# A change to a kernel

A Trainium2 kernel in raw Bass. Each change is traced through the code before it is run; then its result is given, and at the end why.

## The inputs

The reference program's inputs, by name, type and shape:

~~~text
L0_attn_a_x: float32 [16, 256, 128]
L0_attn_a_A_log: float32 [4, 64]
L0_attn_a_Dp: float32 [4, 128]
L0_attn_a_W_in: float32 [4, 512, 128]
L0_attn_a_b_in: float32 [4, 512]
L0_attn_a_W_xp: float32 [4, 64, 256]
L0_attn_a_b_xp: float32 [4, 64]
L0_attn_a_W_dt: float32 [4, 128, 256]
L0_attn_a_b_dt: float32 [4, 128]
L0_attn_a_W_out: float32 [4, 128, 256]
L0_attn_a_b_out: float32 [4, 128]
L0_attn_a_W_qkv: float32 [4, 384, 128]
L0_attn_a_b_qkv: float32 [4, 384]
L0_attn_a_W_ao: float32 [4, 128, 128]
L0_attn_a_b_ao: float32 [4, 128]
L0_attn_a_g1: float32 [4, 128]
L0_attn_a_be1: float32 [4, 128]
L0_attn_a_g2: float32 [4, 128]
L0_attn_a_be2: float32 [4, 128]
L0_attn_a_W_f1: float32 [4, 512, 128]
L0_attn_a_b_f1: float32 [4, 512]
L0_attn_a_W_f2: float32 [4, 128, 512]
L0_attn_a_b_f2: float32 [4, 128]
L0_attn_b_Wq: float32 [128, 128]
L0_attn_b_bq: float32 [128]
L0_attn_b_Wk: float32 [128, 128]
L0_attn_b_bk: float32 [128]
L0_attn_b_Wv: float32 [128, 128]
L0_attn_b_bv: float32 [128]
L0_attn_b_Wo: float32 [128, 128]
L0_attn_b_bo: float32 [128]
L0_attn_b_sample_idx: int32 [35]
L0_ffn_router_w: float32 [128, 16]
L0_ffn_expert_bias: float32 [16]
L0_ffn_shared_w1: float32 [1, 128, 512]
L0_ffn_shared_w2: float32 [1, 128, 512]
L0_ffn_shared_w3: float32 [1, 512, 128]
L0_ffn_routed_w1: float32 [16, 128, 128]
L0_ffn_routed_w2: float32 [16, 128, 128]
L0_ffn_routed_w3: float32 [16, 128, 128]
~~~

## The kernel

This version passes the check below. Parts that the changes do not touch are left out, as marked.

~~~python
from contextlib import ExitStack
import concourse.bass as bass
from concourse import mybir
F32 = mybir.dt.float32
F32R = mybir.dt.float32r
I32 = mybir.dt.int32
ALU = mybir.AluOpType
ACT = mybir.ActivationFunctionType
AX = mybir.AxisListType
ds = bass.ds
P = 128
BATCH, SEQ, D = 16, 256, 128
# ... lines 13 to 25 left out
GROUPS = 4
ORDER = [2, 3, 0, 1, 6, 7, 4, 5, 10, 11, 8, 9, 14, 15, 12, 13]
MW = {}
for _name, _n in (("win", 2 * DI), ("wdt", 2 * D), ("wout", 2 * D), ("b_in", 4), ("b_dt", 1), ("b_xp", 1),
                  ("b_out", 1), ("Dp", 1), ("A_log", 1), ("wf1", DF), ("wf2", DF), ("g1", 1), ("be1", 1), ("g2", 1),
                  ("be2", 1), ("b_f1", 4), ("b_f2", 1)):
    MW[_name] = (sum(n for _, n in MW.values()), _n)
MCOLS = sum(n for _, n in MW.values())
MSPLIT = MW["wf1"][0]
TW = {}
for _name, _n in (("wq", D), ("wk", D), ("wv", D), ("wo", 2 * D), ("bvb", D), ("bq", 1), ("bk", 1), ("bo", 1),
                  ("bv", 2)):
    TW[_name] = (sum(n for _, n in TW.values()), _n)
TCOLS = sum(n for _, n in TW.values())
GW = {}
for _name, _n in (("w3", BLOCKS * D), ("router", EXPERTS), ("ebias", EXPERTS)):
    GW[_name] = (sum(n for _, n in GW.values()), _n)
GCOLS = sum(n for _, n in GW.values())
def build_program(nc, x_d, mw_d, xp_d, tw_d, w12_d, gw_d, idx_d, out_d):
    ctx = ExitStack()
    with ctx:
# ... lines 47 to 140 left out
        before = at("before", [P, ntile], where=w)
# ... lines 142 to 165 left out
        hvx = [at(f"hvx{r}", [P, 2, 4, 4, 32], where=w) for r in range(4)]
# ... lines 167 to 169 left out
        hpt = at("hpt", [P, 4, 4, 2, SEQ], where=w)
# ... lines 171 to 198 left out
        ps = ctx.enter_context(nc.psum_tensor("ps", [P, 8, CH], F32))
# ... lines 200 to 313 left out
        hd_q = counter("hd_q", 2)
# ... lines 315 to 323 left out
        hd_mt = counter("hd_mt")
        hd_mx = counter("hd_mx", 32)
        hd_sc = counter("hd_sc", 8)
        hd_exp = counter("hd_exp", 8)
        hd_vp = counter("hd_vp")
        hd_v = counter("hd_v")
        hd_pv = counter("hd_pv", 4)
        hd_raw = counter("hd_raw")
        hd_sel = counter("hd_sel")
        hd_ln = counter("hd_ln")
# ... lines 334 to 336 left out
        hd_ao = counter("hd_ao")
# ... lines 338 to 350 left out
        def nth(s, c, k=0):
            n = counted[s.name][1]
            return n * c + (n * CREDIT + k + 1)
# ... lines 354 to 368 left out
        def sequences(eng, step, last):
            step(0, 0, 0, first=True)
# ... lines 371 to 377 left out
        def heads(eng, step, last):
            step(0, 0, first=True)
# ... lines 380 to 384 left out
            step(15, 3, n1=False, n2=False, n3=False)
# ... lines 386 to 390 left out
        def _(sp):
            for c in range(NC):
                sp.dma_start(res[:, c * CH:(c + 1) * CH], x_d[:, c * CH:(c + 1) * CH]).then_inc(load_x[c], 16)
            for s, n in counted.values():
# ... lines 395 to 412 left out
            def attention(e, probsparse):
# ... lines 414 to 419 left out
                def spill_qk(b, third, r, first=False):
                    B = e * BATCH + b
                    if not first:
# ... lines 423 to 441 left out
                def step(b, third, r, nxt=True, proj=True, first=False):
# ... lines 443 to 446 left out
                    if probsparse and not first:
# ... lines 448 to 452 left out
                for b in (0, 1):
                    spill_qk(b, 0, b, first=b == 0)
# ... lines 455 to 457 left out
            def head_attention(l):
# ... lines 459 to 466 left out
                def scatter(b, r):
                    B = l * BATCH + b
                    sp.wait_ge(hd_spill, every(hd_spill, B))
                    sp.wait_ge(hd_sc, nth(hd_sc, B - 4, 7))
                    rows = hqk_d.rearrange("g d t a j n -> g (d t) a j n")
                    for g in range(GROUPS):
                        sp.dma_start(hqk[r][32 * g:32 * g + 24].bitcast(F32), rows[g]).then_inc(hd_scat, 16)
                def send_max(b, r):
                    B = l * BATCH + b
                    sp.wait_ge(hd_mt, nth(hd_mt, B))
# ... lines 477 to 479 left out
                def step(b, r, first=False, n1=True, n2=True, n3=True):
                    if n3:
                        spill(b + 3)
                    if n1:
# ... lines 484 to 491 left out
            with sp.Fori(0, LAYERS) as l:
# ... lines 493 to 498 left out
                sp.wait_ge(hd_ao, every(hd_ao, l * BATCH + (BATCH - 1)))
# ... lines 500 to 520 left out
        def _(pe):
# ... lines 522 to 601 left out
                    def out(k):
                        C = l * NC + i * 4 + k
                        pe.wait_ge(m3_y, nth(m3_y, C))
                        pe.wait_ge(m3_res, nth(m3_res, C - 2))
                        for kb in range(2):
                            last = mm(ps[:, 6 + k % 2, :], M("wout", kb * P, P), y[:, k % 2, kb, :],
                                      start=kb == 0, stop=kb == 1)
                        last.then_inc(m3_out, 1)
# ... lines 610 to 651 left out
            def attention(e, probsparse, part="middle"):
# ... lines 653 to 676 left out
                def maxima(b, half, r):
                    B = e * BATCH + b
                    pe.wait_ge(at_max, nth(at_max, B, 8 * half + 7))
                    for qt in range(2):
                        last = nc.tensor.transpose(ps[0:8, 7, qt * P:(qt + 1) * P],
                                                   mxs[:, r, 8 * half:8 * half + 8, qt], ident[:])
                    last.then_inc(at_tp, 1)
                def scores(b, p, r):
# ... lines 685 to 688 left out
                    for hh_ in range(2):
                        h = 2 * p + hh_
                        for kt in range(2):
                            last = mm(ps[:, 2 + 2 * (p % 2) + hh_, kt * SEQ:(kt + 1) * SEQ],
                                      k4[r][0:98, h // 4, kt * P:(kt + 1) * P], qv[r][0:98, h, :],
                                      start=True, stop=True)
                    last.then_inc(at_sc, 1)
                def values(b, j, r):
                    B = e * BATCH + b
                    pe.wait_ge(at_exp, nth(at_exp, B, 2 * j + 1))
                    pe.wait_ge(at_oev, nth(at_oev, B, j - 1))
                    if j == 0:
                        pe.wait_ge(at_lo, nth(at_lo, B, 2))
                    for kt in range(2):
                        for g in range(4):
                            last = mm(ps[32 * g:32 * g + 32, 6, (j % 2) * SEQ:(j % 2 + 1) * SEQ],
                                      vx[r][:, kt, 4 * j + g, :], pt[:, j % 2, g, kt, :], start=kt == 0, stop=kt == 1)
                    last.then_inc(at_pv, 1)
# ... lines 707 to 721 left out
                def out(b):
                    pe.wait_ge(at_ob, nth(at_ob, e * BATCH + b))
                    mm(ps[:, 7, 0:SEQ], T("wo", 0, D), onT[:], start=True, stop=True).then_inc(at_aop, 1)
                def mean_v(b, r):
                    mm(ps[:, 7, SEQ:SEQ + 1], T("wv"), xsum[:, r:r + 1], start=True, stop=True).then_inc(at_vmp, 1)
                def step(b, third, r, nxt=True, proj=True, first=False):
                    B = e * BATCH + b
                    t, rn = third + (r + 1) // 3, (r + 1) % 3
                    for p in range(8):
# ... lines 731 to 736 left out
                        if p == 0:
                            pe.wait_ge(at_ao, nth(at_ao, B - 2))
                            if proj:
                                project_qk(b + 2)
                        if p == 1:
                            if not first:
                                values(b - 1, 3, (r + 2) % 3)
                            if proj:
                                pe.wait_ge(at_lo, nth(at_lo, B + 2, 1))
                            maxima(b, 1, r)
                        if p == 2:
                            values(b, 0, r)
                            if not first:
                                pe.wait_ge(at_ml, nth(at_ml, B, 1))
                                to_rows(b - 1, 0)
                        if p == 3 and not first:
                            to_rows(b - 1, 1)
                        if p == 4:
                            values(b, 1, r)
                            if proj:
                                if first:
                                    pe.wait_ge(at_ml, nth(at_ml, B, 1))
                                project_v(b + 2)
                        if p == 5:
                            if proj:
                                pe.wait_ge(at_lo, nth(at_lo, B + 2, 2))
                            else:
                                pe.wait_ge(at_ot, nth(at_ot, B - 1, 1))
                            if probsparse:
                                mean_v(b, r)
                            if nxt:
                                maxima(b + 1, 0, rn)
                        if p == 6:
                            values(b, 2, r)
                            if not first:
                                if nxt:
                                    pe.wait_ge(at_ml, nth(at_ml, B + 1, 0))
                                if probsparse:
                                    pe.wait_ge(at_vm, nth(at_vm, b))
                                to_columns(b - 1)
                        if p == 7 and not first:
                            out(b - 1)
                def last_rows():
                    pe.wait_ge(at_ao, nth(at_ao, e * BATCH + 14))
                    to_rows(15, 0)
                if part == "begin":
                    return [lambda: project_qk(0), lambda: project_v(0), lambda: project_qk(1), lambda: project_v(1)]
                if part == "end":
                    return [last_rows, lambda: to_rows(15, 1), lambda: to_columns(15), lambda: out(15)]
                def last():
                    values(15, 3, 0)
                pe.wait_ge(at_scat[0], scattered(e, 0, 0))
                for h in range(HEADS):
                    if h == HEADS // 2 + 2:
                        pe.wait_ge(at_lo, nth(at_lo, e * BATCH + 1, 2))
                        maxima(0, 0, 0)
                    rows(0, h, 0)
                sequences(pe, step, last)
            def head_attention(l, part="middle"):
                def project_qk(b):
                    B = l * BATCH + b
                    mm(ps[:, 7, 0:SEQ], T("wq"), xa[:, ds(b * SEQ, SEQ)], start=True, stop=True)
                    mm(ps[:, 7, SEQ:CH], T("wk"), xa[:, ds(b * SEQ, SEQ)], start=True, stop=True).then_inc(hd_qk, 1)
                def project_v(b):
                    pe.wait_ge(hd_xs, nth(hd_xs, l * BATCH + b))
                    for t in range(2):
                        last = mm(ps[:, 7, t * P:(t + 1) * P], hxs[:, t * P:(t + 1) * P], T("wv"),
                                  start=True, stop=True)
                    last.then_inc(hd_vp, 1)
                def row(o, r, qt):
                    j, g = ORDER[o] // 4, ORDER[o] % 4
                    return mm(ps[:, o % 2, qt * SEQ:(qt + 1) * SEQ],
                              hqk[r][32 * g:32 * g + 24, 0, j, qt * P:(qt + 1) * P],
                              hqk[r][32 * g:32 * g + 24, 1, j, :], start=True, stop=True)
                def rows(b, o, r):
                    pe.wait_ge(hd_max, nth(hd_max, l * BATCH + b, o - 2))
                    row(o, r, 0)
                    row(o, r, 1).then_inc(hd_am, 1)
                def score(s, r, kt):
                    j, g = s // 4, s % 4
# ... lines 817 to 834 stand in the diff
                        last = nc.tensor.transpose(ps[0:32, 7, qt * P:(qt + 1) * P],
                                                   hhl[:, qt].bitcast(F32).rearrange("p x h -> p (x h)"), ident[:])
                    last.then_inc(hd_tp, 1)
                def sums(b):
                    pe.wait_ge(hd_raw, nth(hd_raw, l * BATCH + b))
                    mm(ps[:, 7, :], spread[:], hraw[:].rearrange("p x n -> p (x n)"), start=True, stop=True)\
                        .then_inc(hd_sel, 1)
                def out(b):
                    pe.wait_ge(hd_on, nth(hd_on, l * BATCH + b))
                    for x in range(2):
                        last = mm(ps[:, 7, 0:SEQ], T("wo", x * D, D), hon[:, x, :], start=x == 0, stop=x == 1)
                    last.then_inc(hd_aop, 1)
                def value_bias():
                    for x in range(2):
                        last = mm(ps[:, 7, 0:1], T("wo", x * D, D), T("bv", x, 1), start=x == 0, stop=x == 1)
                    last.then_inc(hd_bp, 1)
# ... lines 851 to 862 stand in the diff
                            pe.wait_ge(hd_scat, every(hd_scat, B + 2))
                        ahead, o, ra = (1, 8 + 2 * p, (r + 1) % 4) if p < 4 else (2, 2 * p - 8, (r + 2) % 4)
                        both = n1 if p < 4 else n2
                        pe.wait_ge(hd_exp, nth(hd_exp, B, p - 2))
                        for u in range(2):
                            if both:
                                pe.wait_ge(hd_max, nth(hd_max, B + ahead, o + u - 2))
                                row(o + u, ra, 0)
                            score(2 * p + u, r, 0)
# ... lines 872 to 902 stand in the diff
                            elif n1:
                                pe.wait_ge(hd_v, nth(hd_v, B + 1))
# ... lines 905 to 920 stand in the diff
                    project_qk(0)
                def first_v():
                    pe.wait_ge(hd_q, nth(hd_q, l * BATCH, 1))
                    project_v(0)
                def second_qk():
                    pe.wait_ge(hd_v, nth(hd_v, l * BATCH))
                    project_qk(1)
                def third_qk():
                    pe.wait_ge(hd_q, nth(hd_q, l * BATCH + 1, 1))
                    pe.wait_ge(ln_aff, nth(ln_aff, l * (2 * NC) + 1))
                    project_qk(2)
                def last_sums():
                    pe.wait_ge(hd_ao, nth(hd_ao, l * BATCH + 14))
                    sums(15)
                def last_out():
                    pe.wait_ge(hd_ln, nth(hd_ln, l * BATCH + 15))
                    out(15)
                if part == "begin":
                    return [first_qk, first_v, second_qk, third_qk]
                if part == "end":
                    return [last_sums, last_out]
                pe.wait_ge(ln_aff, every(ln_aff, l * (2 * NC) + (NC - 1)))
                pe.wait_ge(hd_scat, every(hd_scat, l * BATCH))
                for o in range(HEADS):
                    if o == 8:
                        pe.wait_ge(hd_q, nth(hd_q, l * BATCH + 2, 1))
                        value_bias()
                    rows(0, o, 0)
                pe.wait_ge(hd_scat, every(hd_scat, l * BATCH + 1))
                for o in range(8):
                    if o == 2:
                        pe.wait_ge(hd_bo, nth(hd_bo, l))
                        maxima(0)
                    rows(1, o, 1)
                heads(pe, step, last)
            def all_of(steps):
                for step in steps:
                    step()
            def router(n, c):
                def step():
                    pe.wait_ge(ln_unit, nth(ln_unit, n * NC + c))
                    for t in range(4 * c, 4 * c + 4):
                        last = mm(ps[:, 6, t * EXPERTS:(t + 1) * EXPERTS], xa[:, t * P:(t + 1) * P], G("router"),
                                  start=True, stop=True)
                    if c == NC - 1:
                        last.then_inc(pe_step, 1)
                return step
            def routers(n):
                return {((c + 2) // 4, (c + 2) % 4): router(n, c) for c in range(NC - 2)}
            def gates(n):
                pe.wait_ge(gates_ready, n + 1)
                for c in range(NC):
                    for t in range(4):
                        last = nc.tensor.transpose(ps[0:EXPERTS, c, t * P:(t + 1) * P], sg[:, 4 * c + t, :], ident[:])
                    last.then_inc(gates_rows, 1)
            def experts(n):
                pe.wait_ge(gates_set, n + 1)
                pe.wait_ge(w3_set, n + 1)
                def up(c, u, k):
                    C = n * NC + c
                    s = k % 2
                    if k == 0:
                        pe.wait_ge(e_xl, nth(e_xl, C, n))
                    if k < 2:
                        pe.wait_ge(e_m, nth(e_m, C - 1, BLOCKS - 2 + k))
                    else:
                        pe.wait_ge(e_m, nth(e_m, C, k - 2))
                    for bank, wh, wl in ((0, w1h, w1l), (2, w2h, w2l)):
                        o = ps[:, bank + s, :]
                        mm(o, wh[:, k, :], xh[:, u, :], start=True, stop=False)
                        mm(o, wh[:, k, :], xl[:, u, :], start=False, stop=False)
                        last = mm(o, wl[:, k, :], xh[:, u, :], start=False, stop=True)
                        last.then_inc(e_h if bank == 0 else e_g, 1)
                        if bank == 0 and k >= SHARED:
                            mm(ps[:, 4 + s, :], esel[:, k - SHARED, :], gateT[:, ds(c * CH, CH)], start=True, stop=True)
                def down(c, u, k):
                    C = n * NC + c
                    pe.wait_ge(e_lo, nth(e_lo, C, k))
                    if k == 0:
                        pe.wait_ge(e_out, nth(e_out, C - 2))
# ... lines 1001 to 1044 left out
            with pe.Fori(0, LAYERS) as l:
# ... lines 1046 to 1057 left out
                norm(l * 2 + 2, xa, ready=lambda c: pe.wait_ge(hd_ao, nth(hd_ao, l * BATCH + c * 2 + 1)),
# ... lines 1059 to 1087 left out
        def _(act):
# ... lines 1089 to 1166 left out
            def attention(e, probsparse, part="middle"):
# ... lines 1168 to 1200 left out
                def step(b, third, r, nxt=True, proj=True, first=False):
                    for p in range(8):
                        if p == 7 and not first:
# ... lines 1204 to 1207 left out
                        if p == 1:
                            if not first:
# ... lines 1210 to 1223 left out
            def head_attention(l, part="middle"):
                def evac_qk(b):
# ... lines 1226 to 1228 left out
                    for a, bias in enumerate(("bq", "bk")):
                        A(hqk32[:, a, :], ps[:, 7, a * SEQ:(a + 1) * SEQ], ACT.Identity, bias=T(bias)).then_inc(hd_q, 1)
                def lay_v(b, r):
                    B = l * BATCH + b
                    act.wait_ge(hd_vp, nth(hd_vp, B))
                    A(hvx[r][:].rearrange("p t g j c -> p (t g j c)").rearrange("p (x c) -> p x c", c=64)
                      [:, :, 0:48].rearrange("p x (y c) -> p x y c", c=8)[:, :, 0:6:5, :],
                      ps[:, 7, 0:SEQ].rearrange("p (x y d) -> p x y d", y=2, d=DH), ACT.Copy).then_inc(hd_v, 1)
                def max_rows(b):
# ... lines 1238 to 1240 left out
                    A(hmt[:], ps[0:32, 7, 0:SEQ], ACT.Copy).then_inc(hd_mt, 1)
                def exps(b, p):
                    B = l * BATCH + b
                    j, g = p // 2, 2 * (p % 2)
                    act.wait_ge(hd_sc, nth(hd_sc, B, p))
                    act.wait_ge(hd_pv, nth(hd_pv, B - 1, j))
                    A(hpt[:, j, g:g + 2, :, :], ps[:, 2 + g:4 + g, :], ACT.Exp, scale=QSCALE).then_inc(hd_exp, 1)
                def raw(b):
                    B = l * BATCH + b
                    act.wait_ge(hd_pv, nth(hd_pv, B, 3))
                    act.wait_ge(hd_on, nth(hd_on, B - 1))
                    A(hraw[:].rearrange("p x n -> p (x n)"), ps[:, 6, :], ACT.Copy).then_inc(hd_raw, 1)
                def reciprocal(b):
# ... lines 1254 to 1256 left out
                    A(hrec[:].rearrange("p x n -> p (x n)"), ps[:, 7, :], ACT.Ln).then_inc(hd_ln, 1)
                    act.wait_ge(hd_ln, nth(hd_ln, B))
                    A(hrec[:], hrec[:], ACT.Exp, scale=-1.0).then_inc(hd_rec, 1)
                def step(b, r, first=False, n1=True, n2=True, n3=True):
                    for p in range(8):
                        exps(b, p)
                        if p == 0 and n1:
                            lay_v(b + 1, (r + 1) % 4)
                        if p == 1 and not first:
# ... lines 1266 to 1268 left out
                        if p == 4 and not first:
                            reciprocal(b - 1)
                        if p == 5 and n1:
# ... lines 1272 to 1366 left out
        def _(dve):
# ... lines 1368 to 1492 left out
            def attention(e, probsparse, part="middle"):
# ... lines 1494 to 1514 left out
                def maxima(b, h, r):
                    B = e * BATCH + b
                    dve.wait_ge(at_am, nth(at_am, B, h))
                    V.tensor_reduce(mxs[:, r, h, :], ps[:, h % 2, :].rearrange("p (t k) -> p t k", t=2), AX.X, ALU.max)\
                        .then_inc(at_max, 1)
# ... lines 1520 to 1541 left out
                def step(b, third, r, nxt=True, proj=True, first=False):
                    rn = (r + 1) % 3
                    for p in range(8):
                        if p == 0 and probsparse and proj:
                            sum_x(b + 2, (r + 2) % 3)
                        if nxt:
                            maxima(b + 1, 2 * p, rn)
                            maxima(b + 1, 2 * p + 1, rn)
# ... lines 1550 to 1554 left out
                        if p in (2, 3) and not first:
# ... lines 1556 to 1566 left out
                        if p == 6 and probsparse and not first:
                            select(b - 1, (r + 2) % 3)
                        if p == 7 and not first:
# ... lines 1570 to 1586 left out
                for h in range(HEADS):
                    if h == HEADS // 2 + 3:
                        minus_max_low(0, 0)
                    maxima(0, h, 0)
                sequences(dve, step, lambda: None)
            def head_attention(l, part="middle"):
                def maxima(b, o, r):
                    B = l * BATCH + b
                    j, g = ORDER[o] // 4, ORDER[o] % 4
                    dve.wait_ge(hd_am, nth(hd_am, B, o))
                    V.tensor_reduce(hmx[:, r, :, 4 * g + j], ps[:, o % 2, :].rearrange("p (t k) -> p t k", t=2), AX.X,
                                    ALU.max).then_inc(hd_max, 1)
# ... lines 1599 to 1606 left out
                def add_out(b):
                    B = l * BATCH + b
                    dve.wait_ge(hd_aop, nth(hd_aop, B))
                    V.scalar_tensor_tensor(xa[:, ds(b * SEQ, SEQ)], ps[:, 7, 0:SEQ], hbo[:],
                                           xa[:, ds(b * SEQ, SEQ)], ALU.add, ALU.add).then_inc(hd_ao, 1)
                def step(b, r, first=False, n1=True, n2=True, n3=True):
                    for p in range(8):
                        ahead, o, ra = (1, 8 + 2 * p, (r + 1) % 4) if p < 4 else (2, 2 * p - 8, (r + 2) % 4)
                        if n1 if p < 4 else n2:
                            maxima(b + ahead, o, ra)
                            maxima(b + ahead, o + 1, ra)
                        if p == 3 and n1:
                            minus_max(b + 1, (r + 1) % 4)
                        if p == 7 and not first:
# ... lines 1621 to 1623 left out
                for o in range(HEADS):
                    maxima(0, o, 0)
                minus_max(0, 0)
                for o in range(8):
                    maxima(1, o, 1)
# ... lines 1629 to 1793 left out
        def _(pool):
# ... lines 1795 to 1828 left out
            def clear_values(l):
                for r in range(4):
                    last = G_.memset(hvx[r][:], 0.0)
# ... lines 1832 to 1834 left out
                for r in range(4):
                    last = G_.memset(hvx[r][:].rearrange("p t g j c -> p (t g j c)").rearrange("p (x c) -> p x c", c=64)
                                     [:, :, 16:50:33], 1.0)
                last.then_inc(pool_step, 1)
            def head_attention(l):
# ... lines 1840 to 1844 left out
                def parts(b):
                    B = l * BATCH + b
                    pool.wait_ge(hd_q, nth(hd_q, B, 1))
# ... lines 1848 to 1861 left out
                def step(b, r, first=False, n1=True, n2=True, n3=True):
                    if n3:
                        parts(b + 3)
                    if not first:
# ... lines 1866 to 1901 left out
            columns = spread[:].rearrange("p (g m) -> p g m", g=GROUPS)
            for first, n, source in ((0, 8, 16), (8, 8, 17), (16, 16, 16)):
                t = columns[:, :, first:first + n]
                G_.affine_select(out=t, in_=t, compare_op=ALU.not_equal, fill=1.0, base=-source,
                                 pattern=[[-32, GROUPS], [0, n]], channel_multiplier=1)
# ... lines 1907 to 1917 left out
            with pool.Fori(0, LAYERS) as l:
# ... lines 1919 to 1927 left out
                pool.wait_ge(hd_ao, every(hd_ao, l * BATCH + (BATCH - 1)))
# ... lines 1929 to 2021 left out
~~~

## The check

Each version is built for the chip and then run in the instruction-level simulator with its race detector on. The run must end, and the outputs must be finite and agree with the reference within bounds. A version can fail by a data race, a semaphore race, a deadlock, NaN or inf, wrong values, a read of memory that it has not written, or a refusal by the build. The simulator fills memory that was never written with NaN and refuses most reads of bytes that still belong to an earlier tile. The race detector takes semaphore waits and drains, with what follows from them, as order. Queue order serves between TensorE's matmuls and transposes, except in the row-tile case below; on another engine it does not order a compute instruction's write after an earlier compute instruction's read, whatever the distance. It also counts as data races, when nothing orders them, two engines on one PSUM bank and 32-partition quadrant, reads included; two matmuls from different row tiles of one tiling mode into one bank and quadrant; and two Pool instructions in which different Q7 cores both read or both write the same 16 partitions, the cores being counted from each operand's start partition. A wait on an engine's compute instruction covers its earlier compute instructions. Most reads of SBUF or PSUM bytes last written under another tensor's name are refused, padding included.

## Change 1, to the kernel above

~~~diff
--- before.py
+++ after.py
@@ -817,18 +817,18 @@
                     return mm(ps[:, 2 + g, kt * SEQ:(kt + 1) * SEQ],
                               hqk[r][32 * g:32 * g + 26, 1, j, kt * P:(kt + 1) * P],
                               hqk[r][32 * g:32 * g + 26, 0, j, :], start=True, stop=True)
-                def values(b, j, kt, r):
+                def values(b, j, r):
                     B = l * BATCH + b
-                    if kt == 0:
-                        pe.wait_ge(hd_exp, nth(hd_exp, B, 2 * j + 1))
-                    if j == 0 and kt == 0:
+                    pe.wait_ge(hd_exp, nth(hd_exp, B, 2 * j + 1))
+                    if j == 0:
                         pe.wait_ge(hd_raw, nth(hd_raw, B - 1))
                         pe.wait_ge(hd_v, nth(hd_v, B))
-                    for g in range(GROUPS):
-                        last = mm(ps[32 * g:32 * g + 32, 6, (j // 2) * SEQ:(j // 2 + 1) * SEQ], hvx[r][:, kt, g, j, :],
-                                  hpt[:, j, g, kt, :], start=j % 2 + kt == 0, stop=j % 2 + kt == 2)
-                    if kt == 1:
-                        last.then_inc(hd_pv, 1)
+                    for kt in range(2):
+                        for g in range(GROUPS):
+                            last = mm(ps[32 * g:32 * g + 32, 6, (j // 2) * SEQ:(j // 2 + 1) * SEQ],
+                                      hvx[r][:, kt, g, j, :], hpt[:, j, g, kt, :],
+                                      start=j % 2 + kt == 0, stop=j % 2 + kt == 2)
+                    last.then_inc(hd_pv, 1)
                 def maxima(b):
                     pe.wait_ge(hd_mlo, nth(hd_mlo, l * BATCH + b))
                     for qt in range(2):
@@ -851,12 +851,6 @@
                 def step(b, r, first=False, n1=True, n2=True, n3=True):
                     B = l * BATCH + b
                     for p in range(8):
-                        if p == 7 and not first:
-                            if n1:
-                                pe.wait_ge(hd_mt, nth(hd_mt, B + 1))
-                            else:
-                                pe.wait_ge(hd_ln, nth(hd_ln, B - 1))
-                            out(b - 1)
                         if p == 0:
                             pe.wait_ge(hd_mx, every(hd_mx, B))
                         if p == 4 and n2:
@@ -872,31 +866,18 @@
                             if both:
                                 row(o + u, ra, 1).then_inc(hd_am, 1)
                             last = score(2 * p + u, r, 1)
-                            if u == 1:
-                                last.then_inc(hd_sc, 1)
-                            if u == 0 and p == 0 and not first:
-                                values(b - 1, 2, 1, (r + 3) % 4)
-                            if u == 0 and p == 1 and not first:
-                                values(b - 1, 3, 0, (r + 3) % 4)
-                            if u == 0 and p == 3:
-                                values(b, 0, 0, r)
-                            if u == 0 and p == 4:
-                                values(b, 0, 1, r)
-                            if u == 0 and p == 5:
-                                values(b, 1, 0, r)
-                            if u == 0 and p == 6:
-                                values(b, 1, 1, r)
-                            if u == 0 and p == 7:
-                                values(b, 2, 0, r)
+                        last.then_inc(hd_sc, 1)
                         if p == 0 and n1:
                             pe.wait_ge(hd_mt, nth(hd_mt, B))
-                            pe.wait_ge(hd_ao, nth(hd_ao, B - 2))
+                            pe.wait_ge(hd_ao, nth(hd_ao, B - 1))
                             project_v(b + 1)
                         if p == 1 and not first:
-                            values(b - 1, 3, 1, (r + 3) % 4)
+                            values(b - 1, 3, (r + 3) % 4)
                         if p == 2 and n3:
                             pe.wait_ge(hd_v, nth(hd_v, B + 1))
                             project_qk(b + 3)
+                        if p == 3:
+                            values(b, 0, r)
                         if p == 4 and not first:
                             if n3:
                                 pe.wait_ge(hd_q, nth(hd_q, B + 3, 1))
@@ -905,16 +886,24 @@
                             else:
                                 pe.wait_ge(hd_ao, nth(hd_ao, B - 2))
                             sums(b - 1)
-                        if p == 5 and n1:
-                            if first:
-                                pe.wait_ge(hd_q, nth(hd_q, B + 3, 1))
+                        if p == 5:
+                            values(b, 1, r)
+                            if n1:
+                                if first:
+                                    pe.wait_ge(hd_q, nth(hd_q, B + 3, 1))
+                                else:
+                                    pe.wait_ge(hd_ln, nth(hd_ln, B - 1))
+                                maxima(b + 1)
+                        if p == 6:
+                            values(b, 2, r)
+                        if p == 7 and not first:
+                            if n1:
+                                pe.wait_ge(hd_mt, nth(hd_mt, B + 1))
                             else:
                                 pe.wait_ge(hd_ln, nth(hd_ln, B - 1))
-                            maxima(b + 1)
+                            out(b - 1)
                 def last():
-                    values(15, 2, 1, 3)
-                    values(15, 3, 0, 3)
-                    values(15, 3, 1, 3)
+                    values(15, 3, 3)
                 def first_qk():
                     pe.wait_ge(m3_res, every(m3_res, l * NC + (NC - 1)))
                     pe.wait_ge(ln_aff, nth(ln_aff, l * (2 * NC)))
~~~

### Trace

1. Hunks in the diff's order.
   - `values` loses its `kt` argument. Both `kt` halves are now issued in one call into bank 6, with `hd_exp`, `hd_raw` and `hd_v` waited and `hd_pv` incremented once.
   - In PE `step`, `out(b - 1)` (bank 7, `hd_aop`) leaves the head of p == 7, together with its `hd_mt` or `hd_ln` wait.
   - The interleaved half calls after u == 0 go, and `hd_sc` is attached after the u loop.
   - The wait before `project_v(b + 1)` goes from `nth(hd_ao, B - 2)` to `nth(hd_ao, B - 1)`.
   - Whole `values` calls stand at p == 1 (j = 3 of b-1), p == 3 (j = 0), p == 5 (j = 1) and p == 6 (j = 2).
   - `out(b - 1)` stands at the end of p == 7.
   - `last` shrinks to `values(15, 3, 3)`.

2. `values` first. Do the start and stop flags still make one group per column half?
   - For j = 0: kt = 0 has start (0 + 0 == 0), kt = 1 has neither. For j = 1: kt = 0 has sum 1 and neither, kt = 1 has stop (sum 2).
   - j = 2 and 3 repeat this on columns 256 to 511.
   - Between j = 0 and j = 1 no other group opens in bank 6. The start of j = 2 clears the bits of the whole bank and quadrant, but the first column group is complete by then, and its data stays. The Trainium skill's PSUM page says that only bits are cleared.
   - The order kt outer, g inner gives each 32-partition quadrant its kt = 0 before its kt = 1. The sequence of sums per quadrant is that of the old code.

3. Do the `values` calls cover each j once, in order?
   - Step b issues j = 0, 1, 2 at p = 3, 5, 6. Step b+1 issues j = 3 at p = 1, with `(r + 3) % 4` as slot, which is r - 1.
   - `last` issues j = 3 for b = 15 with r = 3. That is four `hd_pv` increments per b, matching `counter("hd_pv", 4)`.

4. Can the moved `hd_exp` waits be met?
   - j = 0 at p = 3 needs `nth(hd_exp, B, 1)`, the exps of p = 0 and 1, whose scores went out at p = 0 and 1.
   - j = 1 at p = 5 needs exp index 3. j = 2 at p = 6 needs exp index 5, from the scores of p = 5, already issued.
   - j = 3 of b-1 at p = 1 needs index 7, from step b-1.
   - ACT's `exps(b, p)` waits `nth(hd_pv, B - 1, p // 2)`. Exps p = 0 to 5 need j at most 2 of b-1, issued in step b-1. Exps 6 and 7 need j = 3, issued at p = 1 of step b.
   - PE's own guard `nth(hd_exp, B, p - 2)` asks at p = 7 for exp 5, and `values` at p = 6 already waited for it. No cycle arises here.

5. `hd_raw` for `values(b, 0, r)` at p = 3: it asks for raw(b-1), which waits `nth(hd_pv, B - 1, 3)`, issued at p = 1, and `nth(hd_on, B - 2)`. The latter belongs to the previous image's chain, whose sums went out at p = 4 of step b-1. The old code met the same need at p = 3. The bank 6 write after ACT's read is closed by this wait, and j = 1, 2 follow it on PE.

6. `last.then_inc(hd_sc, 1)` after the u loop: `last` is score(2p + 1, r, 1), as before. PE matmuls complete in program order, so it covers the four score matmuls. `row` still increments `hd_am` per qt = 1.

7. The `hd_ao` wait. What does `nth(hd_ao, B - 1)` ask for?
   - `nth` returns `n * c + (n * CREDIT + k + 1)`. With n = 1 and k = 0 it is c + CREDIT + 1.
   - The item-c increment is in `add_out(b)`: `dve.wait_ge(hd_aop, nth(hd_aop, B))`, then `.then_inc(hd_ao, 1)`. So `nth(hd_ao, c)` means that `add_out` of image c has completed.
   - Past the initial credit, `hd_aop` is raised only by `last.then_inc(hd_aop, 1)` in PE `out(b)`.

8. First trip, l = 0, b = 0: `nth(hd_ao, -1)` = CREDIT. By the form of `nth`, that is the initial credit, so it passes. With `first=True`, step 0 issues no `out`. In later layers the same wait asks for image 15 of the layer before, sent by `last_out`.

9. Second trip, b = 1, B = 1, p = 0, with `n1` true.
   - The wait is now for CREDIT + 1, which needs `add_out(0)`, which needs `hd_aop` of image 0, that is `out(0)`.
   - Where is `out(0)` issued? Only `out(b - 1)` with b = 1, at p == 7 of this same `step`, and `last_out` handles image 15 alone.
   - PE issues in order and stands at p == 0, so p == 7 is never reached.
   - Could something else raise `hd_ao`? DVE's `add_out` is the printed producer. The surviving waits confirm the count: `last_sums` waits for item 14 after step 15, whose p == 7 sends `out(14)`; the p == 4 `else` branch of step b waits for `B - 2` before `sums(b - 1)`.
   - `out(0)` also needs `hd_on` of image 0, which follows `sums(0)` at p == 4 of step 1, again later on PE. The chain is circular twice over.
   - The old `B - 2` asked at b = 1 for item -1, and at b = 2 for item 0, from `out(0)` sent in step 1.

10. Would the engines drain elsewhere and free PE? ACT runs on until `lay_v(2)`, which waits `hd_vp` of image 2, the very `project_v` behind the stuck wait. DVE runs on until it needs `hd_am` rows that PE has not issued. SP and Pool hang on the counters downstream. Nobody can raise `hd_ao`.

11. The move of `out(b - 1)` to the end of p == 7: bank 7 was last written by `maxima(b + 1)` at p = 5, and `hd_mt` of B + 1 orders ACT's read of it before `out`. The next user of bank 7 is `project_v` at p = 0 of the following step, and `add_out(b - 1)` must have read it first. There `nth(hd_ao, B' - 2)` with B' = B + 1 would name exactly item b-1. The new `B' - 1` names item b, one too many, so the wait is stricter than any producer can satisfy.

12. Forecast: the flags, slots and bank reuse of the whole `values` calls hold. The `hd_ao` wait at b = 1, p = 0 in the first pass of head attention is certain on every schedule, and no race precedes it in the changed lines. The run should stop in a deadlock with PE waiting for `CREDIT + 1` on `hd_ao`.

Verdict before the run: it deadlocks (chance of passing: 3 in 100).

### Result

The version deadlocked.

~~~text
DeadlockException: Deadlock detected!
simulate(): machine quiescent with 7 timeline(s) still parked — deadlock:
  Core 0: PE waits for DVE, DVE waits for PE.
  The program has branches, so an instruction said to be still to come may never run.
  Core 0: PE is stuck at I-13961 (FusedRegOps, just before kernel.py:803): hd_ao (Sem239) is 4 and must be >= 5. DVE I-10049 (TensorScalarPtr, kernel.py:1599) would add 1, but comes 33 instructions after I-9970, where DVE is stuck; 7 more instructions would add to it.
  Core 0: DVE is stuck at I-9970 (TensorReduce, kernel.py:1586): hd_am (Sem221) is 106 and must be >= 107. PE I-1406 (Matmult, kernel.py:808) adds 1 on each pass of its loop, and PE is stuck in that loop at I-13961; 127 more instructions would add to it.
  Core 0: SP is stuck at I-13884 (FusedRegOps, just before kernel.py:465): hd_parts (Sem218) is 8 and must be >= 9. PL I-12956 (TensorTensor, kernel.py:1844) adds 1 on each pass of its loop, and PL is stuck in that loop at I-14278; 7 more instructions would add to it.
  Core 0: PL is stuck at I-14278 (FusedRegOps, just before kernel.py:1839): hd_q (Sem216) is 16 and must be >= 18. ACT I-6862 (Activation, kernel.py:1219) adds 1 on each pass of its loop, and ACT is stuck in that loop at I-7034; 15 more instructions would add to it.
  Core 0: ACT is stuck at I-7034 (Activation, kernel.py:1223): hd_vp (Sem230) is 6 and must be >= 7. PE I-1355 (Matmult, kernel.py:803) adds 1 on each pass of its loop, and PE is stuck in that loop at I-13961; 7 more instructions would add to it.
~~~

## Trying a fix

Step 9 found this fault. PE's `hd_ao` 4, needing 5, is `nth(hd_ao, B - 1)` at B = 1 with CREDIT 4, awaiting the later `out(0)`. A repair can name item `B - 2`, whose `out` ended the previous step, keeping the guard on bank 7.

~~~diff
--- before.py
+++ after.py
@@ -870,5 +870,5 @@
                         if p == 0 and n1:
                             pe.wait_ge(hd_mt, nth(hd_mt, B))
-                            pe.wait_ge(hd_ao, nth(hd_ao, B - 1))
+                            pe.wait_ge(hd_ao, nth(hd_ao, B - 2))
                             project_v(b + 1)
                         if p == 1 and not first:
~~~

At B = 1 the wait asks for item -1, already counted; from b = 2 on in each layer it asks for the `add_out` whose `out` closed the previous step. That read of bank 7 therefore still precedes `project_v`. The whole `values` calls and the later `out` remain. Their waits on `hd_exp`, `hd_raw` and `hd_pv` have earlier producers. The remaining risk is a hidden cycle or semaphore race in left-out lines, and it looks small. Chance of passing: 93 in 100.

The patched version passed the check.

The run confirms that naming item `B - 2` ends the deadlock; the patched version was not run on a chip. One point in the forecast needs correcting: the `values` calls wait on `hd_exp`, `hd_raw` and `hd_v`, and they raise `hd_pv`, on which ACT waits. The patch cures the fault: the wait still orders the read of bank 7 by `add_out` before `project_v`. It gives up only the raised index; the whole `values` calls and the later `out` stay, though no run tested either alone. `attention` already waits for `nth(at_ao, B - 2)`, so no printed place needs the same repair.

## Why change 1 failed

The deciding rule is in the code: one in-order PE program must not wait for work that it issues later. Before the change, `B - 2` named the last `out` already issued, whose `add_out` reads bank 7 before `project_v` overwrites it. A chip would hang too, since the wait can never be met; the Trainium skill's page on debugging hangs names unsatisfiable semaphore waits as a cause.

The trace in hindsight. Step 9 decided the case, and steps 7 and 8 supply its arithmetic; all three hold. Step 10's account of the stuck engines matches the report, including ACT at `lay_v` of image 2. Step 7's one increment per image rested on the default of `counter`, whose body is left out; the counts now support it. The patched version, which differs from the failing one only in this wait, settles for the simulator the regrouped `values` calls and the moved `out(b - 1)` of steps 2 to 6 and 11, as they stand together.

To carry over. When a change moves the issue of a producer later in a software-pipelined step, or raises the index of a wait, find where the same engine issues the work that the awaited item depends on, and check at the first trip without credit that it comes before the wait.
